# Phase-one endpoint gather on GpSimd: index staging ring, loop unroll and waits, plus the split of normalise tiles between VectorE and ScalarE

A Trainium2 kernel in raw Bass, reviewed for correctness before it was run.

## The reference

~~~python
import numpy as np
import jax
import jax.numpy as jnp
def _softmax(x, axis=-1):
    return jax.nn.softmax(x, axis=axis)
def _gelu(x):
    return jax.nn.gelu(x, approximate=True)
def _silu(x):
    return jax.nn.silu(x)
def _sigmoid(x):
    return jax.nn.sigmoid(x)
def _layernorm(x, axis=-1, eps=1e-05):
    m = jnp.mean(x, axis=axis, keepdims=True)
    v = jnp.var(x, axis=axis, keepdims=True)
    return (x - m) / jnp.sqrt(v + eps)
def _scatter_add(tgt, idx, src, axis=0):
    return tgt.at[idx].add(src)
def _segment_sum(src, seg, n):
    return jax.ops.segment_sum(src, seg, n)
kernel_name = 'mk_gnn_preln_d1_gnn_r32_8821ce'
def setup_inputs(seed: int=0):
    np.random.seed(seed)
    _w = jnp.asarray
    def _rec_inputs():
        import jax
        import jax.numpy as jnp
        _gk = jax.random.key(seed)
        x = -0.000202 + 1 * jax.random.normal(jax.random.fold_in(_gk, 1), (50000, 128), jnp.float32)
        src = jax.random.randint(jax.random.fold_in(_gk, 2), (25000,), 0, 50000, jnp.int32)
        dst = jnp.minimum((50000 * jax.random.uniform(jax.random.fold_in(_gk, 3), (25000,)) ** 2.0).astype(jnp.int32), 49999)
        _o = jnp.argsort(dst, stable=True)
        src = src[_o]
        dst = dst[_o]
        edge_attr_32 = 0.000196303 + 1.00016 * jax.random.normal(jax.random.fold_in(_gk, 11), (25000, 32), jnp.float32)
        return (x, src, dst, edge_attr_32)
    x, src, dst, edge_attr_32 = _rec_inputs()
    def _L0_gnn_setup():
        import jax, jax.numpy as jnp
        import numpy as np
        N = 50000
        E = 25000
        NODE_DIM = 128
        EDGE_DIM = 32
        HIDDEN = 128
        def _linear_params(key, fan_in, fan_out):
            kw, kb = jax.random.split(key)
            bound = 1.0 / np.sqrt(fan_in)
            W = jax.random.uniform(kw, (fan_in, fan_out), minval=-bound, maxval=bound, dtype=jnp.float32)
            b = jax.random.uniform(kb, (fan_out,), minval=-bound, maxval=bound, dtype=jnp.float32)
            return (W, b)
        key = jax.random.key(seed)
        ks = jax.random.split(key, 7)
        h = jax.random.normal(ks[0], (N, NODE_DIM), dtype=jnp.float32)
        edge_index = jax.random.randint(ks[1], (2, E), 0, N, dtype=jnp.int64)
        edge_attr = jax.random.normal(ks[2], (E, EDGE_DIM), dtype=jnp.float32)
        Wm1, bm1 = _linear_params(ks[3], 2 * NODE_DIM + EDGE_DIM, HIDDEN)
        Wm2, bm2 = _linear_params(ks[4], HIDDEN, HIDDEN)
        Wu1, bu1 = _linear_params(ks[5], NODE_DIM + HIDDEN, HIDDEN)
        Wu2, bu2 = _linear_params(ks[6], HIDDEN, NODE_DIM)
        return {'h': h, 'edge_attr': edge_attr, 'Wm1': Wm1, 'bm1': bm1, 'Wm2': Wm2, 'bm2': bm2, 'Wu1': Wu1, 'bu1': bu1, 'Wu2': Wu2, 'bu2': bu2, 'edge_index': edge_index}
    _L0_gnn_all = _L0_gnn_setup()
    _L0_gnn_in = {k: v for k, v in _L0_gnn_all.items() if k in ('Wm1', 'bm1', 'Wm2', 'bm2', 'Wu1', 'bu1', 'Wu2', 'bu2')}
    del _L0_gnn_all
    return {'x': x, 'src': src, 'dst': dst, 'edge_attr_32': edge_attr_32, 'L0_gnn_Wm1': _L0_gnn_in['Wm1'], 'L0_gnn_bm1': _L0_gnn_in['bm1'], 'L0_gnn_Wm2': _L0_gnn_in['Wm2'], 'L0_gnn_bm2': _L0_gnn_in['bm2'], 'L0_gnn_Wu1': _L0_gnn_in['Wu1'], 'L0_gnn_bu1': _L0_gnn_in['bu1'], 'L0_gnn_Wu2': _L0_gnn_in['Wu2'], 'L0_gnn_bu2': _L0_gnn_in['bu2']}
def reference(x, src, dst, edge_attr_32, L0_gnn_Wm1, L0_gnn_bm1, L0_gnn_Wm2, L0_gnn_bm2, L0_gnn_Wu1, L0_gnn_bu1, L0_gnn_Wu2, L0_gnn_bu2):
    import jax
    import jax.numpy as jnp
    def _L0_gnn_ref(h, edge_attr, Wm1, bm1, Wm2, bm2, Wu1, bu1, Wu2, bu2, edge_index):
        import jax, jax.numpy as jnp
        import numpy as np
        N = 50000
        E = 25000
        NODE_DIM = 128
        EDGE_DIM = 32
        HIDDEN = 128
        def _linear_params(key, fan_in, fan_out):
            kw, kb = jax.random.split(key)
            bound = 1.0 / np.sqrt(fan_in)
            W = jax.random.uniform(kw, (fan_in, fan_out), minval=-bound, maxval=bound, dtype=jnp.float32)
            b = jax.random.uniform(kb, (fan_out,), minval=-bound, maxval=bound, dtype=jnp.float32)
            return (W, b)
        src = edge_index[0]
        dst = edge_index[1]
        msg_input = jnp.concatenate([h[src], h[dst], edge_attr], axis=-1)
        x = jax.nn.relu(msg_input @ Wm1 + bm1)
        messages = jax.nn.relu(x @ Wm2 + bm2)
        agg = jax.ops.segment_sum(messages, dst, num_segments=N)
        update_input = jnp.concatenate([h, agg], axis=-1)
        u = jax.nn.relu(update_input @ Wu1 + bu1)
        h_new = h + (u @ Wu2 + bu2)
        return h_new
    edge_index = jnp.stack([src, dst])
    h = jnp.maximum(_layernorm(x, axis=-1), 0.0)
    x = x + _L0_gnn_ref(h, edge_attr_32, L0_gnn_Wm1, L0_gnn_bm1, L0_gnn_Wm2, L0_gnn_bm2, L0_gnn_Wu1, L0_gnn_bu1, L0_gnn_Wu2, L0_gnn_bu2, edge_index)
    return x
_drawn_inputs = setup_inputs
def setup_inputs(seed=0):
    import zlib
    import numpy as np
    out = dict(_drawn_inputs(seed))
    spreads = {}
    factors = {'edge_attr_32': 8.0,
     'L0_gnn_Wm1': 6.792,
     'L0_gnn_bm1': 25.389,
     'L0_gnn_Wm2': 4.96,
     'L0_gnn_bm2': 33.164,
     'L0_gnn_bu1': 6.228,
     'L0_gnn_bu2': 4.107}
    for name, (base, spread) in spreads.items():
        noise = np.random.default_rng([zlib.crc32(name.encode()), seed]).standard_normal(out[name].shape)
        drawn = base * np.exp(spread * noise) if base else spread * noise
        out[name] = jnp.asarray(drawn.astype(out[name].dtype))
    for name, factor in factors.items():
        out[name] = (out[name] * factor).astype(out[name].dtype)
    return out
~~~

## The kernel before

This version passed the check below.

~~~python
from contextlib import ExitStack
import numpy as np
import concourse.bass as bass
from concourse import mybir
F32 = mybir.dt.float32
F32R = mybir.dt.float32r
I32 = mybir.dt.int32
ALU = mybir.AluOpType
ACT = mybir.ActivationFunctionType
AX_X = mybir.AxisListType.X
P = 128
N, E, D, DE = 50000, 25000, 128, 32
W = 4 * P
STEPS = -(-E // W)
ET = 4 * STEPS
SPARE = 3
GROUPS = -(-N // W)
LAST = N - W
NEW = (GROUPS - 1) * W
EPS = 1e-5
STAT = 12
TABLE = 18
assert GROUPS == 2 * STEPS and (NEW - LAST) % 4 == 0
def run_steps(eng, total, first, last, unroll, body):
    first, last = -(-first // unroll) * unroll, last // unroll * unroll
    for s in range(first):
        body(s, s % unroll, s // unroll)
    with eng.Fori(first // unroll, last // unroll) as use:
        for slot in range(unroll):
            body(use * unroll + slot, slot, use)
    for s in range(last, total):
        body(s, s % unroll, s // unroll)
def at_least(s, k):
    return not isinstance(s, int) or s >= k
def below(s, k):
    return not isinstance(s, int) or s < k
def build(nc, x, ends, dst_rows, dst_cols, edge_t, wm1, bm1, wm2, bm2, wu1, bu1, wu2, bu2, out):
    with ExitStack() as ctx:
        def sb(name, shape, dt=F32, on=ctx):
            return on.enter_context(nc.sbuf_tensor(name, shape, dt))
        def ps(name, shape, dt=F32):
            return ctx.enter_context(nc.psum_tensor(name, shape, dt))
        def sem(name):
            return ctx.enter_context(nc.semaphore(name))
        ht_d = nc.dram_tensor("ht_scratch", (GROUPS, P, W), F32).ap()
        xh_d = nc.dram_tensor("xh_scratch", (GROUPS, P, W), F32).ap()
        ext_d = nc.dram_tensor("extremes_scratch", (2, ET), F32).ap()
        rng_d = nc.dram_tensor("ranges_scratch", (GROUPS, 2), I32).ap()
        w_src, w_dst, w_msg = sb("w_src", [P, D]), sb("w_dst", [P, D]), sb("w_msg", [P, D])
        w_edge = sb("w_edge", [DE, D])
        w_uh, w_ua, w_out = sb("w_uh", [P, D]), sb("w_ua", [P, D]), sb("w_out", [P, D])
        b_m1, b_m2, b_u1 = sb("b_m1", [P, 1]), sb("b_m2", [P, 1]), sb("b_u1", [P, 1])
        b_out = sb("b_out", [P, W])
        dst_f = sb("dst_f", [P, ET + SPARE])
        node = sb("node", [P, W])
        minus_base = sb("minus_base", [P, GROUPS])
        ranges = sb("ranges", [1, GROUPS * 2], I32)
        msgs = sb("msgs", [P, ET + SPARE, D])
        ht_i, xh_i = sb("ht_i", [P, 4, W]), sb("xh_i", [P, 4, W])
        ht = sb("ht", [P, 2, 4, W])
        xh_o = sb("xh_o", [P, 2, 2, W])
        banks = [ps(f"bank{i}", [P, W]) for i in range(8)]
        s_w = sem("weights_loaded")
        s_idx = sem("indices_loaded")
        s_cst = sem("constants_made")
        s_pre = sem("table_steps")
        s_ext = sem("extremes_moved")
        s_rng = sem("ranges_moved")
        s_xn = [sem(f"nodes_loaded{i}") for i in range(4)]
        s_xg = [sem(f"ends_gathered{i}") for i in range(4)]
        s_cp = sem("ends_copied")
        s_stat = sem("stat")
        s_sd = sem("sd_ready")
        s_zv = sem("z_by_vector")
        s_za = sem("z_by_scalar")
        s_xh = sem("xh_ready")
        s_tr = sem("transposed")
        s_ht = sem("ht_ready")
        s_hus, s_hu = sem("wh_summed"), sem("wh_ready")
        s_m1, s_m2, s_msg = sem("m1_summed"), sem("m2_summed"), sem("msg_summed")
        s_m1t, s_m2t, s_msgs = sem("m1t_ready"), sem("m2t_ready"), sem("msgs_ready")
        s_sto = [sem(f"scratch_stored{i}") for i in range(2)]
        s_ldh = [sem(f"ht_loaded{i}") for i in range(4)]
        s_ldx = [sem(f"xh_loaded{i}") for i in range(4)]
        s_hot, s_hot_x = sem("onehots_ready"), sem("more_onehots_ready")
        s_hi, s_hi_x = sem("high_parts_ready"), sem("more_high_parts_ready")
        s_lo, s_lo_x = sem("low_parts_ready"), sem("more_low_parts_ready")
        s_used = [sem(f"further_tiles_used{i}") for i in range(2)]
        s_agg = sem("u_summed")
        s_sum, s_pre_u = sem("edge_sums_copied"), sem("pre_u_ready")
        s_ut = sem("u_ready")
        s_xb = sem("xh_biased")
        s_sel, s_bias, s_bias_lo = sem("row_sel_steps"), sem("bias_rows_made"), sem("bias_low_made")
        s_o = sem("out_summed")
        s_fin = sem("out_ready")
        s_out = [sem(f"out_stored{i}") for i in range(4)]
        def load_h(sp, g, slot):
            sp.dma_start(ht_i[:, slot, :], ht_d[g]).then_inc(s_ldh[slot], 16)
        def load_xh(sp, g, slot):
            sp.dma_start(xh_i[:, slot, :], xh_d[g]).then_inc(s_ldx[slot], 16)
        with ExitStack() as one:
            ident = sb("ident", [P, P], on=one)
            ends_all = sb("ends_all", [P, STEPS, 8], I32, on=one)
            ends_now = sb("ends_now", [P, 4, 8], I32, on=one)
            dst_i = sb("dst_i", [P, ET + SPARE], I32, on=one)
            minus_i = sb("minus_i", [P, GROUPS], I32, on=one)
            rows_i = sb("rows_i", [ET // 2, 2, P], I32, on=one)
            ext = sb("ext", [ET // 2, 2, 2], on=one)
            base_i = sb("base_i", [GROUPS, 1], I32, on=one)
            first, last = sb("first", [GROUPS, 1], on=one), sb("last", [GROUPS, 1], on=one)
            lo_f, hi_f = sb("lo_f", [GROUPS, 1], on=one), sb("hi_f", [GROUPS, 1], on=one)
            rng_i = sb("rng_i", [GROUPS, 2], I32, on=one)
            xg = sb("xg", [P, 4, 8, D], on=one)
            xn = sb("xn", [P, 4, 8, D], on=one)
            zn = sb("zn", [P, 2, 8, D], on=one)
            edge = sb("edge", [DE, 4, W], on=one)
            bn = sb("bn", [P, 2, 16, 6], on=one)
            pair, diff = sb("pair", [P, 16, 2], on=one), sb("diff", [P, 16], on=one)
            sq, var, sd = (sb(n, [P, 16], on=one) for n in ("sq", "var", "sd"))
            veps, r0, r1, r2 = (sb(n, [P, 16], on=one) for n in ("veps", "r0", "r1", "r2"))
            mean, rstd, shift = (sb(n, [P, 2, 16], on=one) for n in ("mean", "rstd", "shift"))
            m1t, m2t = sb("m1t", [P, W], on=one), sb("m2t", [P, W], on=one)
            spare = zn[:, 0, :, :].rearrange("p t d -> p (t d)")
            ext_all = spare[:, 0:2 * ET].rearrange("p (a k) -> p a k", a=2)
            up_f, down_f = spare[:, 2 * ET:3 * ET], spare[:, 3 * ET:4 * ET]
            spare = zn[:, 1, :, :].rearrange("p t d -> p (t d)")[0:GROUPS]
            reaches, hit = spare[:, 0:ET], spare[:, ET:2 * ET]
            ahead, behind = spare[:, 2 * ET:3 * ET], spare[:, 3 * ET:4 * ET]
            rows_f = xh_o[0:ET // 2, 0, 0, 0:2 * P].rearrange("q (k e) -> q k e", k=2)
            node_i = xh_o[:, 0, 1, :].bitcast(I32)
            up_i, down_i = xh_o[:, 1, 0, 0:ET].bitcast(I32), xh_o[:, 1, 0, ET:2 * ET].bitcast(I32)
            p_tr, (p_m1, p_m2, p_msg, p_hu) = banks[0:4], banks[4:8]
            def sync_1(sp):
                sp.dma_start(ends_all[:], ends).then_inc(s_idx, 16)
                sp.dma_start(rows_i[:], dst_rows).then_inc(s_ext, 16)
                def load_nodes(s, slot):
                    if below(s, STEPS - 1):
                        sp.dma_start(xn[:, slot].rearrange("p (h j) d -> p h (j d)", h=2),
                                     x[bass.ds(s * 2 * W, 2 * W), :].rearrange("(h p j) d -> p h (j d)", h=2, p=P)
                                     ).then_inc(s_xn[slot], 16)
                    else:
                        for h, row in enumerate((s * 2 * W, LAST)):
                            sp.dma_start(xn[:, slot, 4 * h:4 * h + 4],
                                         x[row:row + W, :].rearrange("(p j) d -> p j d", p=P)).then_inc(s_xn[slot], 16)
                    sp.dma_start(edge[:, slot], edge_t[:, bass.ds(s * W, W)]).then_inc(s_xn[slot], 16)
                load_nodes(0, 0)
                sp.dma_start(dst_i[:], dst_cols).then_inc(s_ext, 16)
                sp.dma_start(b_m1[:], bm1).then_inc(s_w, 16)
                sp.dma_start(b_m2[:], bm2).then_inc(s_w, 16)
                sp.dma_start(b_u1[:], bu1).then_inc(s_w, 16)
                sp.wait_ge(s_pre, 3)
                for a in range(2):
                    sp.dma_start(ext_d[a].rearrange("(q k) -> q k", k=2), ext[:, a, :]).then_inc(s_ext, 16)
                load_nodes(1, 1)
                sp.wait_ge(s_ext, 64)
                for a in range(2):
                    sp.dma_start(ext_all[:, a, :], ext_d[a].partition_broadcast(P)).then_inc(s_ext, 16)
                for to, of in ((w_src, wm1[0:D]), (w_dst, wm1[D:2 * D]), (w_edge, wm1[2 * D:2 * D + DE]), (w_msg, wm2),
                               (w_ua, wu1[D:2 * D])):
                    sp.dma_start(to[:], of).then_inc(s_w, 16)
                load_nodes(2, 2)
                load_nodes(3, 3)
                for to, of in ((w_uh, wu1[0:D]), (w_out, wu2), (b_out, bu2)):
                    sp.dma_start(to[:], of).then_inc(s_w, 16)
                sp.wait_ge(s_pre, TABLE)
                sp.dma_start(rng_d, rng_i[:]).then_inc(s_rng, 16)
                sp.wait_ge(s_rng, 16)
                sp.dma_start(ranges[:], rng_d.rearrange("(o g) c -> o (g c)", o=1)).then_inc(s_rng, 16)
                def body(s, slot, use):
                    if not below(s, STEPS - 1) and below(s, STEPS + 1):
                        for g in range(2 * (s - STEPS + 1), 2 * (s - STEPS + 2)):
                            load_h(sp, g, g)
                            load_xh(sp, g, g)
                    if below(s, STEPS - 1) and at_least(s, 3):
                        sp.wait_ge(s_xh, 2 * (s - 2))
                        sp.wait_ge(s_m1, s - 2)
                        load_nodes(s + 1, (slot + 1) % 4)
                    if at_least(s, 3):
                        to, half = bass.ds(2 * (s - 3), 2), (slot + 1) % 2
                        sp.wait_ge(s_ht, 4 * (s - 2))
                        sp.wait_ge(s_hu, s - 2)
                        sp.dma_start(ht_d[to].rearrange("g p f -> p g f"), ht[:, half, 2:4]).then_inc(s_sto[half], 16)
                        sp.wait_ge(s_xh, 2 * (s - 2))
                        sp.dma_start(xh_d[to].rearrange("g p f -> p g f"), xh_o[:, half]).then_inc(s_sto[half], 16)
                run_steps(sp, STEPS + 3, 4, STEPS - 2, 4, body)
                sp.wait_ge(s_rng, 32)
            def gpsimd_1(pool):
                pool.iota(base_i[:], [[0, 1]], base=0, channel_multiplier=W).then_inc(s_cst, 1)
                pool.iota(up_i, [[1, ET]], base=1, channel_multiplier=0).then_inc(s_cst, 1)
                pool.iota(down_i, [[-1, ET]], base=ET, channel_multiplier=0).then_inc(s_cst, 1)
                pool.iota(node_i, [[1, 4], [4, P]], base=0, channel_multiplier=0).then_inc(s_cst, 1)
                pool.iota(minus_i[:], [[-W, GROUPS]], base=0, channel_multiplier=0).then_inc(s_cst, 1)
                pool.memset(ident[:], 0.0).then_inc(s_cst, 1)
                pool.memset(msgs[:, ET:, :], 0.0).then_inc(s_cst, 1)
                pool.wait_ge(s_idx, 16)
                pool.tensor_copy(ends_now[:, 0], ends_all[:, 0, :]).then_inc(s_cp, 1)
                def body(s, slot, use):
                    pool.wait_ge(s_cp, s + 1)
                    if at_least(s, 4):
                        pool.wait_ge(s_tr, 4 * (s - 3) - 2)
                    if below(s, STEPS - 1):
                        if at_least(s, 3):
                            pool.wait_ge(s_xg[(slot + 1) % 4], 128 * use + (128 if slot == 3 else 0))
                        pool.tensor_copy(ends_now[:, (slot + 1) % 4], ends_all[:, s + 1, :]).then_inc(s_cp, 1)
                    for t in range(8):
                        pool.indirect_dma_start(
                            xg[:, slot, t, :], None, x,
                            bass.IndirectOffsetOnAxis(ap=ends_now[:, slot, t:t + 1], axis=0)).then_inc(s_xg[slot], 16)
                    if not at_least(s, 1):
                        pool.wait_ge(s_cst, 6)
                        pool.affine_select(out=ident[:], in_=ident[:], compare_op=ALU.not_equal, fill=1.0, base=0,
                                           pattern=[[-1, P]], channel_multiplier=1).then_inc(s_cst, 1)
                run_steps(pool, STEPS, 4, STEPS - 1, 4, body)
            def start_table(dve, did):
                dve.wait_ge(s_ext, 32)
                did(dve.tensor_copy(rows_f, rows_i[:]))
                did(dve.tensor_reduce(ext[:, 0, :], rows_f, AX_X, ALU.min), False)
                did(dve.tensor_reduce(ext[:, 1, :], rows_f, AX_X, ALU.max), False)
                did(dve.tensor_copy(dst_f[:], dst_i[:]), False)
                dve.wait_ge(s_cst, 5)
                did(dve.tensor_copy(node[:], node_i), False)
                did(dve.tensor_copy(minus_base[:], minus_i[:]), False)
                did(dve.tensor_copy(up_f, up_i), False)
                did(dve.tensor_copy(down_f, down_i))
                did(dve.memset(minus_base[:, GROUPS - 1:GROUPS], -float(LAST)), False)
                did(dve.tensor_scalar(first[:], base_i[:], float(LAST), None, ALU.min), False)
                did(dve.tensor_scalar(last[:], base_i[:], float(LAST), float(W - 1), ALU.min, ALU.add))
            def finish_table(dve, did):
                dve.wait_ge(s_ext, 96)
                did(dve.tensor_scalar(reaches, ext_all[0:GROUPS, 1, :], first[:], None, ALU.is_ge))
                did(dve.scalar_tensor_tensor(out=hit, in0=ext_all[0:GROUPS, 0, :], scalar=last[:],
                                             in1=reaches, op0=ALU.is_le, op1=ALU.mult))
                dve.tensor_tensor(ahead, hit, up_f[0:GROUPS], ALU.mult)
                did(dve.tensor_tensor(behind, hit, down_f[0:GROUPS], ALU.mult))
                dve.tensor_reduce(hi_f[:], ahead, AX_X, ALU.max)
                did(dve.tensor_reduce(lo_f[:], behind, AX_X, ALU.max))
                did(dve.tensor_scalar(r0[0:GROUPS, 0:1], lo_f[:], 2.0, None, ALU.max))
                dve.tensor_scalar(rng_i[:, 0:1], r0[0:GROUPS, 0:1], -1.0, float(ET), ALU.mult, ALU.add)
                did(dve.tensor_scalar(r1[0:GROUPS, 0:1], r0[0:GROUPS, 0:1], -1.0, float(ET + 2), ALU.mult, ALU.add))
                did(dve.tensor_tensor(rng_i[:, 1:2], r1[0:GROUPS, 0:1], hi_f[:], ALU.max))
            VECTOR_TILES = 10
            def vector_1(dve):
                steps = [0]
                def did(ins, wait=True):
                    steps[0] += 1
                    ins.then_inc(s_pre, 1)
                    if wait:
                        dve.wait_ge(s_pre, steps[0])
                start_table(dve, did)
                def stat_of_nodes(s, slot, t):
                    dve.bn_stats(bn[:, slot % 2, 8 + t, :], xn[:, slot, t, :])
                def stat_of_ends(s, slot, use):
                    dve.wait_ge(s_xg[slot], 128 * use + 128)
                    for t in range(8):
                        ins = dve.bn_stats(bn[:, slot % 2, t, :], xg[:, slot, t, :])
                    ins.then_inc(s_stat, 1)
                def statistics(s, slot, between):
                    half = slot % 2
                    if at_least(s, 2):
                        dve.wait_ge(s_za, 2 * (s - 1))
                        dve.wait_ge(s_zv, 3 * (s - 1))
                    dve.wait_ge(s_stat, STAT * s + 1)
                    dve.tensor_tensor(pair[:], bn[:, half, :, 1:3], bn[:, half, :, 4:6], ALU.add).then_inc(s_stat, 1)
                    dve.tensor_tensor(diff[:], bn[:, half, :, 1], bn[:, half, :, 4], ALU.subtract).then_inc(s_stat, 1)
                    between(0)
                    dve.wait_ge(s_stat, STAT * s + 3)
                    dve.scalar_tensor_tensor(out=sq[:], in0=diff[:], scalar=0.25, in1=diff[:], op0=ALU.mult,
                                             op1=ALU.mult).then_inc(s_stat, 1)
                    dve.tensor_scalar(mean[:, half], pair[:, :, 0], 0.5, None, ALU.mult).then_inc(s_stat, 1)
                    between(1)
                    dve.wait_ge(s_stat, STAT * s + 5)
                    dve.scalar_tensor_tensor(out=var[:], in0=pair[:, :, 1], scalar=1.0 / D, in1=sq[:], op0=ALU.mult,
                                             op1=ALU.add).then_inc(s_stat, 1)
                    between(2)
                    dve.wait_ge(s_stat, STAT * s + 6)
                    dve.tensor_scalar(veps[:], var[:], EPS, None, ALU.add).then_inc(s_stat, 1)
                    for i in range(3, 6):
                        between(i)
                    dve.wait_ge(s_sd, s + 1)
                    dve.reciprocal(r0[:], sd[:]).then_inc(s_stat, 1)
                    between(6)
                    dve.wait_ge(s_stat, STAT * s + 8)
                    dve.scalar_tensor_tensor(out=r1[:], in0=r0[:], scalar=-0.5, in1=r0[:], op0=ALU.mult,
                                             op1=ALU.mult).then_inc(s_stat, 1)
                    between(7)
                    dve.wait_ge(s_stat, STAT * s + 9)
                    dve.tensor_tensor(r2[:], r1[:], veps[:], ALU.mult).then_inc(s_stat, 1)
                    between(8)
                    dve.wait_ge(s_stat, STAT * s + 10)
                    dve.scalar_tensor_tensor(out=rstd[:, half], in0=r2[:], scalar=1.5, in1=r0[:], op0=ALU.add,
                                             op1=ALU.mult).then_inc(s_stat, 1)
                    between(9)
                    dve.wait_ge(s_stat, STAT * s + 11)
                    dve.scalar_tensor_tensor(out=shift[:, half], in0=mean[:, half], scalar=-1.0, in1=rstd[:, half], op0=ALU.mult,
                                             op1=ALU.mult).then_inc(s_stat, 1)
                def x_plus_h(s, slot, h):
                    half = slot % 2
                    dve.scalar_tensor_tensor(
                        out=xh_o[:, half, h, :].rearrange("p (j d) -> p j d", j=4), in0=zn[:, half, 4 * h:4 * h + 4, :],
                        scalar=0.0, in1=xn[:, slot, 4 * h:4 * h + 4, :], op0=ALU.max, op1=ALU.add).then_inc(s_xh, 1)
                def normalise(s, slot):
                    if at_least(s, 2):
                        dve.wait_ge(s_tr, 4 * (s - 1))
                        dve.wait_ge(s_xh, 2 * (s - 1))
                    for t in range(VECTOR_TILES):
                        if t < 8:
                            of = to = xg[:, slot, t, :]
                        else:
                            of, to = xn[:, slot, t - 8, :], zn[:, slot % 2, t - 8, :]
                        ins = dve.tensor_scalar(to, of, mean[:, slot % 2, t:t + 1], rstd[:, slot % 2, t:t + 1],
                                                ALU.subtract, ALU.mult)
                        if t in (3, 7, VECTOR_TILES - 1):
                            ins.then_inc(s_zv, 1)
                def body(s, slot, use):
                    prev, prev2 = (slot - 1) % 4, (slot - 2) % 4
                    if below(s, STEPS):
                        dve.wait_ge(s_xn[slot], 32 * use + 32 + (0 if below(s, STEPS - 1) else 16))
                    def between(i):
                        if i < 8 and below(s, STEPS):
                            stat_of_nodes(s, slot, i)
                        if i == 8 and at_least(s, 2):
                            dve.wait_ge(s_za, 2 * (s - 1))
                            dve.wait_ge(s_zv, 3 * (s - 1))
                            if at_least(s, 4):
                                dve.wait_ge(s_sto[slot % 2], 64 * use + (32 if slot >= 2 else 0) - 32)
                        if i >= 8 and at_least(s, 2):
                            x_plus_h(s - 2, prev2, i - 8)
                    if at_least(s, 1) and below(s, STEPS + 1):
                        statistics(s - 1, prev, between)
                        normalise(s - 1, prev)
                    else:
                        for i in range(10):
                            between(i)
                    if not at_least(s, 1):
                        finish_table(dve, did)
                        assert steps[0] == TABLE
                    if below(s, STEPS):
                        stat_of_ends(s, slot, use)
                run_steps(dve, STEPS + 2, 4, STEPS - 1, 4, body)
            def scalar_1(act):
                act.wait_ge(s_w, 16 * 11)
                def body(s, slot, use):
                    has_norm = at_least(s, 1) and below(s, STEPS + 1)
                    has_msg = at_least(s, 2)
                    prev = (slot - 1) % 4
                    def normalise(tiles):
                        for t in tiles:
                            ins = act.activation(zn[:, prev % 2, t - 8, :], xn[:, prev, t - 8, :], ACT.Identity,
                                                 bias=shift[:, prev % 2, t:t + 1], scale=rstd[:, prev % 2, t:t + 1])
                        ins.then_inc(s_za, 1)
                    def relu(qs):
                        for q in qs:
                            act.wait_ge(s_tr, 4 * (s - 1) + q + 1)
                            act.activation(ht[:, prev % 2, q, :], p_tr[q][:], ACT.Relu).then_inc(s_ht, 1)
                    def w_h(s, half):
                        act.wait_ge(s_hus, s + 1)
                        act.activation(ht[:, half, 2, :], p_hu[:], ACT.Copy).then_inc(s_hu, 1)
                    if has_norm:
                        act.wait_ge(s_stat, STAT * (s - 1) + 7)
                        act.activation(sd[:], veps[:], ACT.Sqrt).then_inc(s_sd, 1)
                    if at_least(s, 3):
                        w_h(s - 3, (slot - 3) % 2)
                    if has_msg:
                        act.wait_ge(s_m1, s - 1)
                        act.activation(m1t[:], p_m1[:], ACT.Relu, bias=b_m1[:]).then_inc(s_m1t, 1)
                        if not below(s, STEPS + 1):
                            w_h(s - 2, slot % 2)
                    if has_norm:
                        act.wait_ge(s_stat, STAT * (s - 1) + 12)
                        normalise(range(VECTOR_TILES, 12))
                    if has_msg:
                        act.wait_ge(s_m2, s - 1)
                        act.activation(m2t[:], p_m2[:], ACT.Relu, bias=b_m2[:]).then_inc(s_m2t, 1)
                    if has_norm:
                        normalise(range(12, 16))
                    if has_norm:
                        relu(range(2))
                    if has_msg:
                        act.wait_ge(s_msg, s - 1)
                        act.activation(msgs[:, bass.ds(4 * (s - 2), 4), :], p_msg[:].rearrange("p (j d) -> p j d", j=4),
                                       ACT.Copy).then_inc(s_msgs, 1)
                    if has_norm:
                        if at_least(s, 3):
                            act.wait_ge(s_sto[prev % 2], 64 * use + (-32, 0, 0, 32)[slot])
                        relu(range(2, 4))
                run_steps(act, STEPS + 2, 4, STEPS - 1, 4, body)
            def tensor_1(pe):
                pe.wait_ge(s_w, 16 * 11)
                pe.wait_ge(s_cst, 8)
                def transposes(s, slot, qs):
                    for q in qs:
                        pe.wait_ge(s_zv, 3 * s + min(q, 2) + 1)
                        if q >= 2:
                            pe.wait_ge(s_za, 2 * s + q - 1)
                        if at_least(s, 1):
                            pe.wait_ge(s_ht, 4 * (s - 1) + q + 1)
                        for j in range(4):
                            of = xg[:, slot, 4 * q + j, :] if q < 2 else zn[:, slot % 2, 4 * (q - 2) + j, :]
                            ins = pe.transpose(p_tr[q][:, j * P:(j + 1) * P], of, ident[:])
                        ins.then_inc(s_tr, 1)
                def messages(s, slot, use, part):
                    if part == 0:
                        pe.wait_ge(s_ht, 4 * s + 2)
                        pe.wait_ge(s_xn[slot], 32 * use + 32 + (0 if below(s, STEPS - 1) else 16))
                        if at_least(s, 1):
                            pe.wait_ge(s_m1t, s)
                        pe.matmul(p_m1[:], w_src[:], ht[:, slot % 2, 0, :], start=True, stop=False)
                        pe.matmul(p_m1[:], w_dst[:], ht[:, slot % 2, 1, :], start=False, stop=False)
                        pe.matmul(p_m1[:], w_edge[:], edge[:, slot, :], start=False, stop=True).then_inc(s_m1, 1)
                        pe.wait_ge(s_ht, 4 * s + 3)
                        if at_least(s, 1):
                            pe.wait_ge(s_hu, s)
                        pe.matmul(p_hu[:], w_uh[:], ht[:, slot % 2, 2, :], start=True, stop=True).then_inc(s_hus, 1)
                    if part == 1:
                        pe.wait_ge(s_m1t, s + 1)
                        pe.matmul(p_m2[:], w_msg[:], m1t[:], start=True, stop=True).then_inc(s_m2, 1)
                    if part == 2:
                        pe.wait_ge(s_m2t, s + 1)
                        if at_least(s, 1):
                            pe.wait_ge(s_msgs, s)
                        for j in range(4):
                            ins = pe.matmul(p_msg[:, j * D:(j + 1) * D], m2t[:, j * P:(j + 1) * P], w_ua[:],
                                            start=True, stop=True)
                        ins.then_inc(s_msg, 1)
                def body(s, slot, use):
                    prev, prev2 = (slot - 1) % 4, (slot - 2) % 4
                    for part, qs in enumerate(((), (0, 1), (2, 3))):
                        if at_least(s, 2):
                            messages(s - 2, prev2, use - (slot < 2), part)
                        if at_least(s, 1) and below(s, STEPS + 1):
                            transposes(s - 1, prev, qs)
                run_steps(pe, STEPS + 2, 4, STEPS - 1, 4, body)
            with nc.Block() as block:
                block.sync(sync_1)
                block.gpsimd(gpsimd_1)
                block.vector(vector_1)
                block.scalar(scalar_1)
                block.tensor(tensor_1)
        with ExitStack() as two:
            hot = sb("hot", [P, 10, W], F32R, on=two)
            high, low = sb("high", [P, 10, D], F32R, on=two), sb("low", [P, 10, D], F32R, on=two)
            pre_u = sb("pre_u", [P, W], on=two)
            u_t = sb("u_t", [P, 2, W], on=two)
            bias_rows, row_sel = sb("bias_rows", [P, W], F32R, on=two), sb("row_sel", [P, P], F32R, on=two)
            row_sel_f = sb("row_sel_f", [P, P], on=two)
            out_o = sb("out_o", [P, 4, W], on=two)
            p_agg, p_out = banks[0:2], banks[2:4]
            def sync_2(sp):
                for half in range(2):
                    sp.wait_ge(s_sto[half], 32 * ((STEPS + 1 - half) // 2))
                def store(g, slot):
                    sp.wait_ge(s_fin, g + 1)
                    if below(g, GROUPS - 1):
                        rows, of = out[bass.ds(g * W, W), :], out_o[:, slot, :]
                    else:
                        rows, of = out[NEW:N, :], out_o[(NEW - LAST) // 4:P, slot, :]
                    sp.dma_start(rows.rearrange("(p j) d -> p (j d)", j=4), of).then_inc(s_out[slot], 16)
                def body(g, slot, use):
                    if at_least(g, 3) and below(g, GROUPS - 1):
                        if slot % 2 == 1:
                            sp.wait_ge(s_pre_u, 2 * use + slot // 2)
                        else:
                            sp.wait_ge(s_agg, g - 2)
                        load_h(sp, g + 1, (slot + 1) % 4)
                    if below(g, GROUPS) and at_least(g, 4):
                        sp.wait_ge(s_fin, g - 3)
                        load_xh(sp, g, slot)
                    if at_least(g, 4):
                        store(g - 4, slot)
                run_steps(sp, GROUPS + 4, 4, GROUPS, 4, body)
                for slot in range(4):
                    sp.wait_ge(s_out[slot], 16 * len(range(slot, GROUPS, 4)))
            class EdgeTiles:
                def __init__(self, eng, name):
                    self.eng = eng
                    self.regs = [eng.alloc_register(f"{name}_range{i}") for i in range(2)]
                    self.count = eng.alloc_register(f"{name}_count")
                    eng.reg_mov(self.count, 0)
                    self.in_pair = [eng.alloc_register(f"{name}_in_pair{i}") for i in range(2)]
                    for count in self.in_pair:
                        eng.reg_mov(count, 1)
                def up_to(self):
                    self.eng.reg_add(self.count, self.count, 1)
                    return self.eng.snap(self.count, min_val=1, max_val=GROUPS * ET)
                def wait_for_slot(self, pair):
                    count = self.in_pair[pair]
                    self.eng.wait_ge(s_used[pair], self.eng.snap(count, min_val=1, max_val=GROUPS * ET))
                    self.eng.reg_add(count, count, 1)
                def visit(self, g, par, regular, more):
                    eng = self.eng
                    eng.load(self.regs, ranges[0:1, bass.ds(g * 2, 2)])
                    lo = eng.snap(self.regs[0], min_val=0, max_val=ET - 2)
                    hi = eng.snap(self.regs[1], min_val=2, max_val=ET)
                    regular(lo, 2 * par, 0)
                    with eng.If(hi > lo + 2):
                        more(lo + 2, 4 + par, None)
                        with eng.If(hi > lo + 3):
                            with eng.Fori(lo + 3, hi, 4) as k:
                                more(k, 6, 0)
                                more(k + 1, 7, 0)
                                with eng.If(hi > k + 2):
                                    more(k + 2, 8, 1)
                                    more(k + 3, 9, 1)
                    regular(lo + 1, 2 * par + 1, 1)
            def gpsimd_2(pool):
                tiles = EdgeTiles(pool, "pool")
                def bias_low():
                    pool.memset(row_sel_f[:], 0.0).then_inc(s_sel, 1)
                    pool.wait_ge(s_sel, 1)
                    pool.memset(row_sel_f[0:1], 1.0).then_inc(s_sel, 1)
                    pool.wait_ge(s_sel, 2)
                    pool.memset(row_sel_f[P // 2:P // 2 + 1], 1.0).then_inc(s_sel, 1)
                    pool.wait_ge(s_sel, 3)
                    pool.wait_ge(s_bias, 1)
                    pool.tensor_tensor(bias_rows[P // 2:P], b_out[P // 2:P], bias_rows[P // 2:P].bitcast(F32), ALU.subtract
                                       ).then_inc(s_bias_lo, 1)
                    pool.wait_ge(s_bias_lo, 1)
                def low_parts(g, slot):
                    def part(k, at):
                        return pool.tensor_tensor(low[:, at, :], msgs[:, k, :], high[:, at, :].bitcast(F32), ALU.subtract)
                    def regular(k, at, n):
                        pool.wait_ge(s_hi, 2 * g + n + 1)
                        part(k, at).then_inc(s_lo, 1)
                    def more(k, at, pair):
                        pool.wait_ge(s_hi_x, tiles.up_to())
                        part(k, at).then_inc(s_lo_x, 1)
                    tiles.visit(g, slot % 2, regular, more)
                def body(g, slot, use):
                    if below(g, GROUPS):
                        low_parts(g, slot)
                    if not at_least(g, 1):
                        bias_low()
                    prev = (slot - 1) % 4
                    if slot % 2 == 1:
                        pool.wait_ge(s_sum, 2 * use + slot // 2 + 1)
                        pool.wait_ge(s_ldh[prev], 16 * use + 16)
                        pool.tensor_tensor(pre_u[:], pre_u[:], ht_i[:, prev, :], ALU.add).then_inc(s_pre_u, 1)
                    elif at_least(g, 2):
                        pool.wait_ge(s_ldx[prev], 16 * (use - (slot < 1)) + 16)
                        pool.tensor_tensor(xh_i[:, prev, :], xh_i[:, prev, :], b_out[:], ALU.add).then_inc(s_xb, 1)
                run_steps(pool, GROUPS + 1, 4, GROUPS, 4, body)
            def vector_2(dve):
                tiles = EdgeTiles(dve, "dve")
                def onehots(g, slot):
                    def onehot(k, at):
                        return dve.tensor_scalar(hot[:, at, :], node[:], dst_f[:, bass.ds(k, 1)],
                                                 minus_base[:, bass.ds(g, 1)], ALU.subtract, ALU.is_equal)
                    def regular(k, at, n):
                        onehot(k, at).then_inc(s_hot, 1)
                    def more(k, at, pair):
                        if pair is not None:
                            tiles.wait_for_slot(pair)
                        tiles.up_to()
                        onehot(k, at).then_inc(s_hot_x, 1)
                    if at_least(g, 2):
                        dve.wait_ge(s_agg, g - 1)
                    tiles.visit(g, slot % 2, regular, more)
                def finish(g, slot, use, odd_before):
                    dve.wait_ge(s_o, g + 1)
                    if slot % 2 == 1:
                        dve.wait_ge(s_xb, odd_before + 1)
                    else:
                        dve.wait_ge(s_ldx[slot], 16 * use + 16)
                    if at_least(g, 4):
                        dve.wait_ge(s_out[slot], 16 * use)
                    dve.tensor_tensor(out_o[:, slot, :], p_out[slot % 2][:], xh_i[:, slot, :], ALU.add
                                      ).then_inc(s_fin, 1)
                def body(g, slot, use):
                    if below(g, GROUPS):
                        onehots(g, slot)
                    if at_least(g, 3):
                        finish(g - 3, (slot - 3) % 4, use - (slot < 3), 2 * use + slot // 2 - 2)
                run_steps(dve, GROUPS + 3, 8, GROUPS, 4, body)
            def scalar_2(act):
                tiles = EdgeTiles(act, "act")
                def high_parts(g, slot):
                    def part(k, at):
                        return act.activation(high[:, at, :], msgs[:, k, :], ACT.Copy)
                    def regular(k, at, n):
                        part(k, at).then_inc(s_hi, 1)
                    def more(k, at, pair):
                        if pair is not None:
                            tiles.wait_for_slot(pair)
                        tiles.up_to()
                        part(k, at).then_inc(s_hi_x, 1)
                    if at_least(g, 2):
                        act.wait_ge(s_agg, g - 1)
                    tiles.visit(g, slot % 2, regular, more)
                def u_of(g, half, of):
                    if at_least(g, 2):
                        act.wait_ge(s_o, g - 1)
                    act.activation(u_t[:, half, :], of, ACT.Relu, bias=b_u1[:]).then_inc(s_ut, 1)
                def body(g, slot, use):
                    if below(g, GROUPS):
                        high_parts(g, slot)
                    if not at_least(g, 1):
                        act.activation(bias_rows[:], b_out[:], ACT.Copy).then_inc(s_bias, 1)
                        act.wait_ge(s_sel, 3)
                        act.activation(row_sel[:], row_sel_f[:], ACT.Copy).then_inc(s_bias, 1)
                    if slot == 1:
                        act.wait_ge(s_agg, g)
                        if at_least(g, 3):
                            act.wait_ge(s_ut, g - 2)
                        act.activation(pre_u[:], p_agg[0][:], ACT.Copy).then_inc(s_sum, 1)
                    elif at_least(g, 2):
                        act.wait_ge(s_pre_u, use)
                        u_of(g - 2, 0, pre_u[:])
                        act.wait_ge(s_agg, g)
                        u_of(g - 1, 1, p_agg[1][:])
                run_steps(act, GROUPS + 1, 4, GROUPS, 2, body)
            def tensor_2(pe):
                tiles = EdgeTiles(pe, "pe")
                for pair in range(2):
                    pe.matmul(p_out[0][:, 0:D], w_out[:], w_out[:], start=True, stop=True).then_inc(s_used[pair], 2)
                def sums(g, slot, use):
                    to = p_agg[slot % 2][:]
                    even = slot % 2 == 0
                    def add(at, stop, start=False):
                        pe.matmul(to, low[:, at, :], hot[:, at, :], start=start, stop=False, skip_group_check=True)
                        return pe.matmul(to, high[:, at, :], hot[:, at, :], start=False, stop=stop,
                                         skip_group_check=True)
                    def regular(k, at, n):
                        pe.wait_ge(s_hot, 2 * g + n + 1)
                        pe.wait_ge(s_lo, 2 * g + n + 1)
                        ins = add(at, n == 1, n == 0 and even)
                        if n == 1:
                            ins.then_inc(s_agg, 1)
                    def more(k, at, pair):
                        count = tiles.up_to()
                        pe.wait_ge(s_hot_x, count)
                        pe.wait_ge(s_lo_x, count)
                        ins = add(at, False)
                        if pair is not None:
                            ins.then_inc(s_used[pair], 1)
                    if even:
                        if at_least(g, 2):
                            pe.wait_ge(s_sum, 2 * use + slot // 2)
                    else:
                        pe.wait_ge(s_ldh[slot], 16 * use + 16)
                        if at_least(g, 2):
                            pe.wait_ge(s_ut, g - 1)
                        pe.matmul(to, w_uh[:], ht_i[:, slot, :], start=True, stop=False, skip_group_check=True)
                    tiles.visit(g, slot % 2, regular, more)
                def outs(g, half):
                    pe.wait_ge(s_ut, g + 1)
                    if at_least(g, 2):
                        pe.wait_ge(s_fin, g - 1)
                    even = half == 0
                    if even:
                        if not at_least(g, 1):
                            pe.wait_ge(s_bias, 2)
                            pe.wait_ge(s_bias_lo, 1)
                        pe.matmul(p_out[half][:], row_sel[:], bias_rows[:], start=True, stop=False,
                                  skip_group_check=True)
                    for j in range(4):
                        ins = pe.matmul(p_out[half][:, j * D:(j + 1) * D], u_t[:, half, j * P:(j + 1) * P],
                                        w_out[:], start=not even, stop=True, skip_group_check=True)
                    ins.then_inc(s_o, 1)
                def body(g, slot, use):
                    if at_least(g, 3):
                        outs(g - 3, (slot - 3) % 2)
                    if below(g, GROUPS):
                        sums(g, slot, use)
                run_steps(pe, GROUPS + 3, 4, GROUPS, 4, body)
            with nc.Block() as block:
                block.sync(sync_2)
                block.gpsimd(gpsimd_2)
                block.vector(vector_2)
                block.scalar(scalar_2)
                block.tensor(tensor_2)
def kernel(**inputs):
    import concourse.bacc as bacc
    from concourse.bass_utils import run_bass_kernel_spmd
    src = np.asarray(inputs["src"]).astype(np.int32)
    dst = np.asarray(inputs["dst"]).astype(np.int32)
    pad = ET * P - E
    both = np.stack([np.pad(a, (0, pad)).reshape(STEPS, 4, P) for a in (src, dst)], 1)
    ends = both.reshape(STEPS, 8, P).transpose(2, 0, 1)
    dst_rows = np.pad(dst, (0, pad), mode="edge").reshape(ET // 2, 2, P)
    dst_cols = np.pad(dst, (0, pad + SPARE * P), constant_values=-1).reshape(ET + SPARE, P).T
    edge_t = np.pad(np.asarray(inputs["edge_attr_32"]), ((0, pad), (0, 0))).T
    def get(name):
        return np.asarray(inputs["L0_gnn_" + name])
    arrays = {
        "x": np.asarray(inputs["x"]), "ends": ends, "dst_rows": dst_rows, "dst_cols": dst_cols, "edge_t": edge_t,
        "wm1": get("Wm1"), "bm1": get("bm1").reshape(D, 1), "wm2": get("Wm2"), "bm2": get("bm2").reshape(D, 1),
        "wu1": get("Wu1"), "bu1": get("bu1").reshape(D, 1), "wu2": get("Wu2"),
        "bu2": np.broadcast_to(get("bu2"), (P, 4, D)).reshape(P, W),
    }
    arrays = {k + "_in": np.ascontiguousarray(v) for k, v in arrays.items()}
    nc = bacc.Bacc("TRN2", target_bir_lowering=False, num_devices=1)
    args = [nc.dram_tensor(k, v.shape, mybir.dt.from_np(v.dtype), kind="ExternalInput").ap() for k, v in arrays.items()]
    out = nc.dram_tensor("out", (N, D), F32, kind="ExternalOutput").ap()
    build(nc, *args, out)
    return run_bass_kernel_spmd(nc, [arrays], core_ids=[0]).results[0]["out"]
~~~

## The change

The GpSimd stream that gathers source and destination rows should spend fewer instructions and waits per step. It stages the indices of two steps with one `tensor_copy` into an eight-slot `ends_now` ring, and waits only on odd steps, each wait covering two steps of gathers. The loop is unrolled eight times so that ring slots stay static, while `xg` and its semaphores keep four slots. One of the sixteen normalise tiles also moves from VectorE to ScalarE to balance the two engines.

~~~diff
--- before.py
+++ after.py
@@ -100,9 +100,9 @@
             sp.dma_start(xh_i[:, slot, :], xh_d[g]).then_inc(s_ldx[slot], 16)
         with ExitStack() as one:
             ident = sb("ident", [P, P], on=one)
             ends_all = sb("ends_all", [P, STEPS, 8], I32, on=one)
-            ends_now = sb("ends_now", [P, 4, 8], I32, on=one)
+            ends_now = sb("ends_now", [P, 8, 8], I32, on=one)
             dst_i = sb("dst_i", [P, ET + SPARE], I32, on=one)
             minus_i = sb("minus_i", [P, GROUPS], I32, on=one)
             rows_i = sb("rows_i", [ET // 2, 2, P], I32, on=one)
             ext = sb("ext", [ET // 2, 2, 2], on=one)
@@ -192,26 +192,31 @@
                 pool.iota(minus_i[:], [[-W, GROUPS]], base=0, channel_multiplier=0).then_inc(s_cst, 1)
                 pool.memset(ident[:], 0.0).then_inc(s_cst, 1)
                 pool.memset(msgs[:, ET:, :], 0.0).then_inc(s_cst, 1)
                 pool.wait_ge(s_idx, 16)
-                pool.tensor_copy(ends_now[:, 0], ends_all[:, 0, :]).then_inc(s_cp, 1)
-                def body(s, slot, use):
-                    pool.wait_ge(s_cp, s + 1)
-                    if at_least(s, 4):
-                        pool.wait_ge(s_tr, 4 * (s - 3) - 2)
-                    if below(s, STEPS - 1):
-                        if at_least(s, 3):
-                            pool.wait_ge(s_xg[(slot + 1) % 4], 128 * use + (128 if slot == 3 else 0))
-                        pool.tensor_copy(ends_now[:, (slot + 1) % 4], ends_all[:, s + 1, :]).then_inc(s_cp, 1)
+                pool.tensor_copy(ends_now[:, 0:4], ends_all[:, 0:4, :]).then_inc(s_cp, 1)
+                pool.wait_ge(s_cp, 1)
+                def body(s, slot8, use8):
+                    slot = slot8 % 4
+                    if slot % 2 == 1 and at_least(s, 3):
+                        pool.wait_ge(s_tr, 4 * (s - 2) - 2)
+                        pool.wait_ge(s_cp, 4 * use8 + (slot8 + 1) // 2)
+                        if at_least(s, 5):
+                            pool.wait_ge(s_xg[slot - 1], 128 * (2 * use8 + slot8 // 4))
+                            pool.wait_ge(s_xg[slot], 128 * (2 * use8 + slot8 // 4))
+                    if slot % 2 == 1 and below(s, STEPS - 3):
+                        n = 2 if below(s, STEPS - 4) else 1
+                        to = (slot8 + 3) % 8
+                        pool.tensor_copy(ends_now[:, to:to + n], ends_all[:, bass.ds(s + 3, n), :]).then_inc(s_cp, 1)
                     for t in range(8):
                         pool.indirect_dma_start(
                             xg[:, slot, t, :], None, x,
-                            bass.IndirectOffsetOnAxis(ap=ends_now[:, slot, t:t + 1], axis=0)).then_inc(s_xg[slot], 16)
+                            bass.IndirectOffsetOnAxis(ap=ends_now[:, slot8, t:t + 1], axis=0)).then_inc(s_xg[slot], 16)
                     if not at_least(s, 1):
                         pool.wait_ge(s_cst, 6)
                         pool.affine_select(out=ident[:], in_=ident[:], compare_op=ALU.not_equal, fill=1.0, base=0,
                                            pattern=[[-1, P]], channel_multiplier=1).then_inc(s_cst, 1)
-                run_steps(pool, STEPS, 4, STEPS - 1, 4, body)
+                run_steps(pool, STEPS, 8, STEPS - 4, 8, body)
             def start_table(dve, did):
                 dve.wait_ge(s_ext, 32)
                 did(dve.tensor_copy(rows_f, rows_i[:]))
                 did(dve.tensor_reduce(ext[:, 0, :], rows_f, AX_X, ALU.min), False)
@@ -237,9 +242,9 @@
                 did(dve.tensor_scalar(r0[0:GROUPS, 0:1], lo_f[:], 2.0, None, ALU.max))
                 dve.tensor_scalar(rng_i[:, 0:1], r0[0:GROUPS, 0:1], -1.0, float(ET), ALU.mult, ALU.add)
                 did(dve.tensor_scalar(r1[0:GROUPS, 0:1], r0[0:GROUPS, 0:1], -1.0, float(ET + 2), ALU.mult, ALU.add))
                 did(dve.tensor_tensor(rng_i[:, 1:2], r1[0:GROUPS, 0:1], hi_f[:], ALU.max))
-            VECTOR_TILES = 10
+            VECTOR_TILES = 9
             def vector_1(dve):
                 steps = [0]
                 def did(ins, wait=True):
                     steps[0] += 1
~~~

## The check

The check is the build for the chip, then a run in the instruction-level simulator with its race detector on. The run must end, and the outputs must be finite and agree with the reference within bounds. The ways it can end:

A. it passes
B. a data race: two accesses to the same memory (SBUF, PSUM or DRAM) that nothing orders, a PSUM bank conflict among them
C. a semaphore race: a wait that different increments can meet, or an increment or clear that is not ordered with a wait and can change what the wait sees
D. deadlock or hang: instructions wait on each other for ever, whether the build finds the cycle, the simulator stops, or the run times out
E. NaN or inf turns up in an output or on the way
F. wrong values: finite, but they differ from the reference by more than the check allows
G. a read of memory that was never written or still holds another tile's data, or an access out of bounds
H. the build refuses the kernel: no space, an operand or instruction that the hardware rules do not allow, or a check of the builder such as low-precision accumulation
I. the chip stops the program with an error

## The review, before the run

Constants: STEPS = 49 and GROUPS = 98. `run_steps(pool, STEPS, 8, STEPS - 4, 8, body)` unrolls s = 0..7, loops use8 = 1..4 (s = 8..39), then unrolls s = 40..48.

**Index staging.** The first copy fills steps 0..3 and is waited for. Odd s then copies steps s+3 and s+4.
- `to = (slot8 + 3) % 8` gives 4, 6, 0, 2, so `to:to + n` never wraps.
- In the loop the largest source range is 42:44.
- In the tail, s = 41 and 43 copy 44:46 and 46:48. s = 45 copies only step 48 into slot 0, and s = 47 copies nothing. All 49 steps are staged in bounds.

**`s_cp` counts.** Before odd s there are 1 + (s-1)/2 copies. The wait `4 * use8 + (slot8 + 1) // 2` equals (s+1)/2, the same number. At s = 3 it is 2, at s = 9 it is 5, at s = 47 it is 24. It covers steps s+1 and s+2, so steps 4/5 are covered at 3, 6/7 at 5, and 48 at 47. No gather reads an uncopied slot.

**Reuse of `ends_now`.** The copy at odd s overwrites the indices of steps s-5 and s-4, whose `xg` slots are slot-1 and slot.
- The wait is `128 * (2 * use8 + slot8 // 4)`: 128 at s = 5 and 7, 256 at s = 9, 384 at s = 13, 1280 at s = 41.
- Each equals eight DMAs times 16 times the uses through s-5 or s-4.

**Least trusted place:** `pool.wait_ge(s_xg[slot - 1], ...)`. Step s-1 has already been issued on that same semaphore, so its increments are in flight during the wait.
- They could stand in for step s-5's increments only if those were still outstanding.
- Before s-1 was issued, the wait at s-2 required `s_tr >= 4*(s-4)-2`, which means both end transposes of step s-5 were done.
- That chain goes through `s_zv` back to VectorE's wait for all 128 increments of s-5.
- The threshold is therefore already met by ordered increments, and the wait is redundant. For s = 5, step 0 is proven complete at s = 3, before step 4 is issued.

**Reuse of `xg`.** Gather k needs the q = 0, 1 transposes of k-4, that is `s_tr >= 4*(k-3)-2`. Odd s waits for `4 * (s - 2) - 2`, exactly the need of k = s+1 and more than that of k = s. Step 4 is covered at 3, step 48 at 47.

**Deadlock.** Odd s now waits for the transposes of s-3 instead of s-4. Those need gather s-3, VectorE body s-2 up to `normalise`, and PE body s-2. In VectorE, `normalise(s-3)` precedes `stat_of_ends(s-2)`, so nothing depends on gather s. There is no cycle. At most four steps of gathers are in flight.

**VECTOR_TILES = 9.**
- `t in (3, 7, VECTOR_TILES - 1)` still gives three `s_zv` increments.
- ScalarE does 9..11 and 12..15, still two `s_za` increments.
- Transpose q = 2 waits for both producers. `x_plus_h` waits for `2*(s-1)` and `3*(s-1)`.
- Tile 9 of `zn` and `xn` gets the same reuse protection as tiles 10 and 11, which ScalarE already handled.
- The table scratch in `zn` is finished in VectorE body 0, before ScalarE's wait for `STAT * (s - 1) + 12` lets it write.
- `shift` and `rstd` cover all 16 tiles, and rounding changes only slightly.

**Space.** Phase one grows by 128 bytes per partition. With 32-byte rounding the total is about 212,480 bytes, against the 212,992 (208 KiB) that the Trainium skill's SBUF page leaves after the DMA scratch. It is tight, and small constants also take room, but it should fit.

**Shapes and operands.** Both sides of the copy are `[P, n, 8]` int32. The gather uses a static slot with `[P, 1]` offsets. The wait values are affine in the loop variable, as in the passing code. PSUM use and phase two are unchanged.

Chances: A 86%, B 3%, C 4%, D 2%, E 0.5%, F 1%, G 0.5%, H 2.5%, I 0.5%.

Forecast: A.

## The result

The version passed the check.

## Which parts matter

Each of these was run through the same check:

- the change without its part at lines 104 to 104 (from `ends_now = sb("ends_now", [P, 4, 8], I32, on=one)`) of the kernel before: was refused by the build ("IndexError: slice (Some(4), Some(6), None) for dimension 1 is out of range [0, 4] for [128, 4, 8] /   line 440, in build: block.gpsimd(gpsimd_1) /   line 218, in gpsimd_1: run_steps(pool, STEPS, 8, STEPS - 4, 8, body)")
- the change without its part at lines 208 to 208 (from `bass.IndirectOffsetOnAxis(ap=ends_now[:, slot, t:t + 1], axis=0)).then`) of the kernel before: failed with a data race ("RaceCondition: Single-core race (core 0) / WRITE(ends_now) without proper synchronization with prior op READ(ends_now) that updates ends_gathered0 to 144, but this WRITE only waited on ends_gathered0 >= 128. / Prior Instruction I-416 :  PL DMACopy out=[dt.float32@xg_set:[[4096, 128], [1, 128]]] in=[dt.float32@x_in_set:[[128, 50000], [1, 128]], dt.int32@ends_now_set:[[64, 128], [1, 1]], R[Pool_last_index_414]] queue=qPoolDynamic mode=Copy oob_is_err=True cce_op=AluOpType.bypass single_packet=False ant_dge_precooked=False  update:S[ends_gathered0]+=16")

## Why

The pass rests on four places in the phase-one gather, and the two leave-out runs decide two of them.

**Ring size.** At s = 1 the copy target is `to = (slot8 + 3) % 8` = 4 with n = 2. The run that kept `ends_now` at four slots was refused by the build with "slice (Some(4), Some(6), None) for dimension 1 is out of range [0, 4]". Eight slots are therefore needed as a matter of shape. `to` takes only 4, 6, 0 and 2, so `to:to + n` never runs past 8.

**Which slot a gather reads.** Gathers read `ends_now[:, slot8, t:t + 1]`, while `xg` and `s_xg` keep four slots. At s = 5 the copy writes ring slots 0 and 1 after waiting for 128 on `s_xg[0]` and `s_xg[1]`. That count covers steps 0 and 1. Step 4 read slot 4, so its unfinished gathers do not touch what is written.

The run with `slot` in place of `slot8` shows the slip. Step 4 then reads ring slot 0, and its first gather raises `ends_gathered0` from 128 to 144. The detector reported a write that "only waited on ends_gathered0 >= 128". By the code, step 4 also used step 0's indices, but the race stopped that run before its outputs could be compared.

**Counts on the ring.** Before odd s there are 1 + (s-1)/2 copies. The wait `4 * use8 + (slot8 + 1) // 2` equals (s+1)/2, which is the same number: 2 at s = 3, 5 at s = 9, 24 at s = 47. It covers the gathers of s+1 and s+2.

The reuse wait `128 * (2 * use8 + slot8 // 4)` gives 128 at s = 5 and 7, and 256 at s = 9. That is the full count through steps s-5 and s-4. Step s-1 has already been issued on the same semaphore, but its increments cannot stand in for missing ones. For s = 5, the wait at s = 3 required `s_tr >= 2`. Those transposes follow `s_zv`, and VectorE raises `s_zv` only after `dve.wait_ge(s_xg[slot], 128 * use + 128)` for step 0. All 128 increments were in before step 4 was issued.

**Reuse of `xg`.** The wait was on every step from step 4 and is now on odd steps from step 3, so it must serve two steps. Gather k overwrites the rows of k-4 and needs `s_tr >= 4*(k-3)-2`. The new `4 * (s - 2) - 2` is that need for k = s+1. Keeping the old `4 * (s - 3) - 2` on odd steps would leave step s+1 uncovered. At s = 3 it would ask for -2, where step 4 needs 2 (not run).

The earlier wait closes no cycle. In VectorE's code `normalise(s - 1, prev)` stands before `stat_of_ends(s, slot, use)`, so the transposes of step s-3 need no gather later than s-3.

**VECTOR_TILES = 9.** Tile 8 becomes the last to raise `s_zv`, so there are still three increments. ScalarE takes tiles 9 to 11 and 12 to 15 and still raises `s_za` twice. Transpose q = 2 waits for both semaphores. Tile 9 now follows the path that tiles 10 and 11 already had.

**Not settled.** Three things were not run: the tile split on its own, the new waits with one removed, and the version without the two `s_xg` waits, which look redundant by the chain above.

## On a chip

No run on a chip is shown, so speed and real timing stay open. The Trainium skill's GPSIMD page says consecutive Pool instructions do not synchronise the Q7 cores; the code has the `s_cp` wait between copy and gather. Whether fewer Pool instructions save time was not measured.

## The review in hindsight

The forecast was right. Two steps decided it. One was working out the `xg` wait for both steps it now serves: "exactly the need of k = s+1 and more than that of k = s". The other was following `s_tr` back to VectorE's wait for 128, which closed the semaphore-race doubt at the place named as least trusted.

The `ends_now` paragraph matched each overwritten slot to steps s-5 and s-4. The run with four-slot reads agrees with that count: once step 4 reads slot 0, the same 128 does not cover even its first gather, which raises the count to 144.

The review dealt with this point lightly. It says that the copy "overwrites the indices of steps s-5 and s-4" and that the gather "uses a static slot", but does not spell out that at s = 5 the 128 suffices because steps s-2, s-1 and s read other ring slots than the ones written. The space estimate was left at "it should fit"; the build settled it.

## What to carry to other kernels

When a staging ring is made deeper than the buffers it feeds, check every reader and writer for which modulus it uses: a reader left on the old one can fall into slots whose reuse wait does not cover it. When waits are thinned to every second step, recompute each threshold for the later of the two steps it must serve. Where later transfers already count on the same semaphore, show that the earlier ones had fully landed before the later ones were issued, since the skill's DMA page warns that mixed increments can meet a count early.
